# A change to a kernel

A Trainium2 kernel in raw Bass. Each change is traced through the code before it is run; then its result is given, and at the end why.

## The inputs

The reference program's inputs, by name, type and shape:

~~~text
x: float32 [32, 32, 256]
itok_B_0_7: int32 [32]
fside_8xS_0: float32 [8, 32]
L0_cond_weights: float32 [8, 32, 32]
L0_ffn_gate_w: float32 [256, 768]
L0_ffn_up_w: float32 [256, 768]
L0_ffn_down_w: float32 [768, 256]
L0_ffn_gate_scale: float32 [768]
L0_ffn_up_scale: float32 [768]
L0_ffn_down_scale: float32 [256]
~~~

## The kernel

This version passes the check below.

~~~python
from contextlib import ExitStack
import concourse.bass as bass
from concourse import mybir
ALU = mybir.AluOpType
ACT = mybir.ActivationFunctionType
BF16 = mybir.dt.bfloat16
F32 = mybir.dt.float32
F32R = mybir.dt.float32r
I32 = mybir.dt.int32
U32 = mybir.dt.uint32
P = 128
def adaln_ffn(
    nc: bass.Bass,
    x: bass.AP,
    subjects: bass.AP,
    consts: bass.AP,
    weights: bass.AP,
    down_scale: bass.AP,
    out: bass.AP,
):
    B, C, T = out.shape
    D = C
    N = 8
    J = P // C
    G = B // J
    KC = T // P
    IC = weights.shape[0]
    HALVES = 2
    TOK = B * D // HALVES
    GH = G // HALVES
    GU = 2 * KC * P
    WCOL = GU + T
    STEPS = IC * HALVES
    LAG = 2
    SLOTS = 4
    BITS = 3
    PAIRS = N // 2
    EARLY = ((0, KC * P), (KC * P, GU), (GU, WCOL))
    LAST = 2
    LO_ROW = 32
    BR = LO_ROW + N
    WARM = (10, 2, 1)
    STEP = [(i, n) for i in range(IC - 3) for n in range(HALVES)] + [(i, n) for n in range(HALVES)
                                                                     for i in range(IC - 3, IC)]
    HALF_DONE = [max(s for s, (_, m) in enumerate(STEP) if m == n) for n in range(HALVES)]
    assert TOK == 512 and B * C == G * P and weights.shape[2] == WCOL
    EXPONENT = 0x7F800000
    HALF_MORE = 0x00400000
    LEAST = 1.5 * 2.0 ** -6
    SHIFT = 2.0 ** (23 - 3)
    BIAS = N * D
    SCALES = BIAS + D
    CONSTS = SCALES + 2 * IC
    FLAT = G
    out_rows = out.rearrange("(g j) c t -> (j c) g t", j=J)
    with ExitStack() as ctx:
        def sb(name, shape, dt=F32):
            return ctx.enter_context(nc.sbuf_tensor(name, shape, dt))
        def ps(name, shape):
            return ctx.enter_context(nc.psum_tensor(name, shape, F32))
        def sem(name):
            return ctx.enter_context(nc.semaphore(name))
        x_sb = sb("x_sb", [P, G, T])
        subj_i = sb("subj_i", [P, G + B], I32)
        const_in = sb("const_in", [P, CONSTS])
        cond_rep = const_in[:, 0:BIAS].rearrange("p (q e d) -> p q e d", e=2, d=D)
        bias_in = const_in[0:BR, BIAS:BIAS + D]
        scale_col = const_in[:, SCALES:CONSTS]
        down_sc = sb("down_sc", [P, T])
        w_in = sb("w_in", [P, IC, WCOL])
        w_big = sb("w_big", [P, IC, WCOL])
        w_q = sb("w_q", [P, IC, WCOL], F32R)
        bit_of = sb("bit_of", [P, BITS], I32)
        iota_p = sb("iota_p", [BR, 1])
        big_least = sb("big_least", [P, 1])
        warm = sb("warm", [P, TOK], BF16)
        ones_f = sb("ones_f", [BR, P])
        ones_r = sb("ones_r", [BR, P], F32R)
        pick_b = sb("pick_b", [BR, B])
        tree = sb("tree", [P, HALVES, PAIRS, GH, D])
        cond_bd = sb("cond_bd", [P, G, P])
        bias_r = sb("bias_r", [BR, D], F32R)
        bias_tok = sb("bias_tok", [BR, B, D], F32R)
        h_hi = sb("h_hi", [P, HALVES, KC, TOK], F32R)
        h_lo = sb("h_lo", [P, HALVES, KC, TOK], F32R)
        silu = sb("silu", [P, 2, TOK])
        fuse = sb("fuse", [P, SLOTS, TOK])
        f_hi = sb("f_hi", [P, SLOTS, TOK], F32R)
        f_lo = sb("f_lo", [P, SLOTS, TOK], F32R)
        y_sc = sb("y_sc", [P, G, T])
        res = sb("res", [P, G, T])
        acc = ps("acc", [P, 4, 512])
        gu = ps("gu", [P, 2, 2, 512])
        warm_ps = gu[:, 0, 0]
        bits_ps = gu[:, 1, 1, 0:BITS * G].bitcast(I32).rearrange("p (k g) -> p k g", g=G)
        subj_in = sem("subj_in")
        const_ld = sem("const_ld")
        down_sc_ld = sem("down_sc_ld")
        x_ld = [sem(f"x_ld{n}") for n in range(HALVES)]
        w_ld = [sem(f"w_ld{i}") for i in range(IC)]
        warm_set = sem("warm_set")
        iota_made = sem("iota_made")
        ones_set = sem("ones_set")
        least_set = sem("least_set")
        bit_set = sem("bit_set")
        bd_zeroed = sem("bd_zeroed")
        bits_made = sem("bits_made")
        bias_pick_made = sem("bias_pick_made")
        tree_even = [sem(f"tree_even{n}") for n in range(HALVES)]
        tree_level = [sem(f"tree_level{n}") for n in range(HALVES)]
        cond_placed = [sem(f"cond_placed{n}") for n in range(HALVES)]
        bias_hi_made = sem("bias_hi_made")
        bias_lo_made = sem("bias_lo_made")
        bias_placed = sem("bias_placed")
        ones_made = sem("ones_made")
        h_made = sem("h_made")
        h_hi_made = sem("h_hi_made")
        h_lo_made = sem("h_lo_made")
        quant_power = sem("quant_power")
        quant_big = sem("quant_big")
        quant_sum = sem("quant_sum")
        quant_done = sem("quant_done")
        early_power = sem("early_power")
        early_big = sem("early_big")
        early_sum = sem("early_sum")
        early_done = sem("early_done")
        gate_made = sem("gate_made")
        up_made = sem("up_made")
        silu_made = sem("silu_made")
        fuse_made = sem("fuse_made")
        f_hi_made = sem("f_hi_made")
        f_lo_first = sem("f_lo_first")
        f_lo_pool = sem("f_lo_pool")
        f_lo_last = sem("f_lo_last")
        down_made = sem("down_made")
        y_made = sem("y_made")
        y_scaled = sem("y_scaled")
        res_dve = sem("res_dve")
        res_pool = sem("res_pool")
        stored = sem("stored")
        block = ctx.enter_context(nc.Block())
        def lo_wait(eng, s):
            if s == 0:
                eng.wait_ge(f_lo_first, 1)
            else:
                eng.wait_ge(f_lo_pool, s)
        @block.sync
        def _(sp):
            def load_x(n):
                sp.dma_start(x_sb[:, n * GH:(n + 1) * GH], x[n]).then_inc(x_ld[n], 16)
            def load_w(i):
                sp.dma_start(w_in[:, i], weights[i]).then_inc(w_ld[i], 16)
            load_x(0)
            load_w(0)
            load_x(1)
            for i in range(1, IC):
                load_w(i)
            sp.dma_start(down_sc[:], down_scale.partition_broadcast(P)).then_inc(down_sc_ld, 16)
            for m0, m1, pool_tiles, dve_tiles in ((0, 2, 1, 1), (2, 4, 2, 2), (4, 5, 3, 2), (5, 7, 4, 3), (7, 8, 4, 4)):
                sp.wait_ge(res_pool, pool_tiles)
                sp.wait_ge(res_dve, dve_tiles)
                sp.dma_start(out_rows[:, m0:m1], res[:, m0:m1]).then_inc(stored, 16)
            sp.wait_ge(stored, 16 * 5)
        @block.scalar
        def _(act):
            act.dma_start(subj_i[:], subjects).then_inc(subj_in, 16)
            act.dma_start(const_in[:], consts).then_inc(const_ld, 16)
            def big(i):
                act.wait_ge(quant_power, i)
                nc.scalar.activation(w_big[:, i], w_big[:, i], ACT.Relu, bias=big_least[:],
                                     scale=SHIFT).then_inc(quant_big, 1)
            nc.scalar.preload_act_table(ACT.Silu)
            act.wait_ge(const_ld, 16)
            nc.scalar.copy(bias_r[:], bias_in).then_inc(bias_hi_made, 1)
            nc.scalar.copy(tree[:, 1], cond_rep[:, :, 0].unsqueeze(2).to_broadcast([P, PAIRS, GH, D])
                           ).then_inc(tree_even[1], 1)
            def place(n):
                groups = slice(n * GH, (n + 1) * GH)
                act.wait_ge(tree_level[n], BITS)
                for j in range(0, 2):
                    rows = slice(j * C, (j + 1) * C)
                    nc.scalar.copy(cond_bd[rows, groups, j * D:(j + 1) * D],
                                   tree[rows, n, 0]).then_inc(cond_placed[n], 1)
            act.wait_ge(bd_zeroed, 1)
            place(0)
            place(1)
            act.wait_ge(least_set, 1)
            for n in range(HALVES):
                for k in range(KC):
                    act.wait_ge(h_made, KC * n + k + 1)
                    nc.scalar.copy(h_hi[:, n, k], acc[:, KC * n + k]).then_inc(h_hi_made, 1)
                if n == 0:
                    big(1)
            def silu_of(s):
                act.wait_ge(gate_made, s + 1)
                if s >= 2:
                    act.wait_ge(fuse_made, s - 1)
                i = STEP[s][0]
                nc.scalar.activation(silu[:, s % 2], gu[:, s % 2, 0], ACT.Silu,
                                     scale=scale_col[:, i:i + 1]).then_inc(silu_made, 1)
            def round_of(s, cols, count):
                act.wait_ge(fuse_made, count)
                if s >= SLOTS:
                    act.wait_ge(down_made, s - SLOTS + 1)
                nc.scalar.copy(f_hi[:, s % SLOTS, cols], fuse[:, s % SLOTS, cols]).then_inc(f_hi_made, 1)
            for s in range(STEPS):
                silu_of(s)
                if s == 1:
                    big(2)
                elif s == 2:
                    big(3)
                elif s == 4:
                    big(4)
                elif s == 5:
                    big(5)
                if s < STEPS - 1:
                    round_of(s, slice(0, TOK), s + 1)
            for q in range(LAST):
                round_of(STEPS - 1, slice(q * TOK // LAST, (q + 1) * TOK // LAST), STEPS + q)
        @block.gpsimd
        def _(pool):
            nc.gpsimd.iota(iota_p[0:LO_ROW], [[0, 1]], base=0, channel_multiplier=1,
                           allow_small_or_imprecise_dtypes=True).then_inc(iota_made, 1)
            pool.wait_ge(iota_made, 1)
            nc.gpsimd.iota(iota_p[LO_ROW:BR], [[0, 1]], base=0, channel_multiplier=1,
                           allow_small_or_imprecise_dtypes=True).then_inc(iota_made, 1)
            pool.wait_ge(bias_hi_made, 1)
            nc.gpsimd.tensor_tensor(bias_r[LO_ROW:BR], bias_in[LO_ROW:BR], bias_r[LO_ROW:BR].bitcast(F32),
                                    ALU.subtract).then_inc(bias_lo_made, 1)
            pool.wait_ge(bias_pick_made, 1)
            pool.wait_ge(bias_lo_made, 1)
            for n in range(HALVES):
                batches = slice(n * TOK // D, (n + 1) * TOK // D)
                shape = [BR, TOK // D, D]
                nc.gpsimd.tensor_tensor(bias_tok[:, batches], pick_b[:, batches].unsqueeze(2).to_broadcast(shape),
                                        bias_r[:].bitcast(F32).unsqueeze(1).to_broadcast(shape),
                                        ALU.mult).then_inc(bias_placed, 1)
            for e, (lo, hi) in enumerate(EARLY):
                pool.wait_ge(early_big, 1 + (lo >= GU))
                nc.gpsimd.tensor_tensor(w_in[:, 0, lo:hi], w_in[:, 0, lo:hi], w_big[:, 0, lo:hi],
                                        ALU.add).then_inc(early_sum, 1)
                pool.wait_ge(early_sum, e + 1)
                nc.gpsimd.tensor_tensor(w_q[:, 0, lo:hi], w_in[:, 0, lo:hi], w_big[:, 0, lo:hi],
                                        ALU.subtract).then_inc(early_done, 1)
            for s in range(1, STEPS - 1):
                pool.wait_ge(f_hi_made, s + 1)
                if s >= SLOTS:
                    pool.wait_ge(down_made, s - SLOTS + 1)
                nc.gpsimd.tensor_tensor(f_lo[:, s % SLOTS], fuse[:, s % SLOTS],
                                        f_hi[:, s % SLOTS].bitcast(F32),
                                        ALU.subtract).then_inc(f_lo_pool, 1)
            for m, scaled in ((1, 1), (2, 2), (4, 3), (5, 4)):
                pool.wait_ge(x_ld[m // GH], 16)
                pool.wait_ge(y_scaled, scaled)
                nc.gpsimd.tensor_tensor(res[:, m], y_sc[:, m], x_sb[:, m], ALU.add).then_inc(res_pool, 1)
        @block.vector
        def _(dve):
            def power(i):
                dve.wait_ge(w_ld[i], 16)
                nc.vector.tensor_scalar(w_big[:, i].bitcast(U32), w_in[:, i].bitcast(U32), EXPONENT,
                                        HALF_MORE, ALU.bitwise_and, ALU.bitwise_or).then_inc(quant_power, 1)
            def early(e, lo, hi):
                dve.wait_ge(w_ld[0], 16)
                nc.vector.tensor_scalar(w_big[:, 0, lo:hi].bitcast(U32), w_in[:, 0, lo:hi].bitcast(U32),
                                        EXPONENT, HALF_MORE, ALU.bitwise_and, ALU.bitwise_or
                                        ).then_inc(early_power, 1)
                dve.wait_ge(early_power, e + 1)
                nc.vector.tensor_scalar(w_big[:, 0, lo:hi], w_big[:, 0, lo:hi], LEAST, SHIFT,
                                        ALU.max, ALU.mult).then_inc(early_big, 1)
            def add_big(i):
                dve.wait_ge(quant_big, i)
                nc.vector.scalar_tensor_tensor(w_in[:, i], w_big[:, i], LEAST * SHIFT,
                                               w_in[:, i], ALU.add, ALU.add).then_inc(quant_sum, 1)
            def take_big(i):
                dve.wait_ge(quant_sum, i)
                nc.vector.scalar_tensor_tensor(w_q[:, i], w_in[:, i], LEAST * SHIFT,
                                               w_big[:, i], ALU.subtract, ALU.subtract
                                               ).then_inc(quant_done, 1)
            nc.vector.memset(warm[:].bitcast(U32), 0).then_inc(warm_set, 1)
            nc.vector.memset(ones_f[:], 1.0).then_inc(ones_set, 1)
            nc.vector.memset(big_least[:], -LEAST * SHIFT).then_inc(least_set, 1)
            for k in range(BITS):
                nc.vector.memset(bit_of[:, k:k + 1], 1 << k).then_inc(bit_set, 1)
            nc.vector.memset(cond_bd[:], 0.0).then_inc(bd_zeroed, 1)
            dve.wait_ge(ones_set, 1)
            nc.vector.tensor_copy(ones_r[:], ones_f[:]).then_inc(ones_made, 1)
            dve.wait_ge(subj_in, 16)
            dve.wait_ge(bit_set, BITS)
            nc.vector.tensor_tensor(bits_ps, subj_i[:, 0:G].unsqueeze(1).to_broadcast([P, BITS, G]),
                                    bit_of[:].unsqueeze(2).to_broadcast([P, BITS, G]),
                                    ALU.bitwise_and).then_inc(bits_made, 1)
            dve.wait_ge(iota_made, 2)
            nc.vector.tensor_tensor(pick_b[:], subj_i[0:BR, FLAT:FLAT + B], iota_p[:].to_broadcast([BR, B]),
                                    ALU.is_equal).then_inc(bias_pick_made, 1)
            def select(n):
                groups = slice(n * GH, (n + 1) * GH)
                for k in range(BITS):
                    left = PAIRS >> k
                    if k == 0:
                        dve.wait_ge(tree_even[n], 1)
                        to = tree[:, n]
                        data = cond_rep[:, :, 1].unsqueeze(2).to_broadcast([P, PAIRS, GH, D])
                    else:
                        dve.wait_ge(tree_level[n], k)
                        step = 1 << (k - 1)
                        to = tree[:, n, 0:PAIRS:2 * step]
                        data = tree[:, n, step:PAIRS:2 * step]
                    mask = bits_ps[:, k, groups].unsqueeze(1).unsqueeze(3).to_broadcast([P, left, GH, D])
                    nc.vector.copy_predicated(to, mask, data).then_inc(tree_level[n], 1)
            def place(n):
                groups = slice(n * GH, (n + 1) * GH)
                dve.wait_ge(tree_level[n], BITS)
                for j in range(2, J):
                    rows = slice(j * C, (j + 1) * C)
                    nc.vector.tensor_copy(cond_bd[rows, groups, j * D:(j + 1) * D],
                                          tree[rows, n, 0]).then_inc(cond_placed[n], 1)
            dve.wait_ge(const_ld, 16)
            nc.vector.tensor_copy(tree[:, 0], cond_rep[:, :, 0].unsqueeze(2).to_broadcast([P, PAIRS, GH, D])
                                  ).then_inc(tree_even[0], 1)
            dve.wait_ge(bits_made, 1)
            select(0)
            dve.wait_ge(bd_zeroed, 1)
            place(0)
            early(0, 0, GU)
            select(1)
            place(1)
            early(1, GU, WCOL)
            def rest_of_h(n):
                for k in range(KC):
                    dve.wait_ge(h_hi_made, KC * n + k + 1)
                    nc.vector.tensor_tensor(h_lo[:, n, k], acc[:, KC * n + k], h_hi[:, n, k].bitcast(F32),
                                            ALU.subtract).then_inc(h_lo_made, 1)
            rest_of_h(0)
            power(1)
            rest_of_h(1)
            add_big(1)
            take_big(1)
            def fuse_of(s, cols):
                dve.wait_ge(up_made, s + 1)
                dve.wait_ge(silu_made, s + 1)
                if s >= SLOTS:
                    lo_wait(dve, s - SLOTS)
                i = STEP[s][0]
                nc.vector.scalar_tensor_tensor(
                    fuse[:, s % SLOTS, cols], gu[:, s % 2, 1, cols], scale_col[:, IC + i:IC + i + 1],
                    silu[:, s % 2, cols], ALU.mult, ALU.mult).then_inc(fuse_made, 1)
            def rest_of(s, cols, count):
                dve.wait_ge(f_hi_made, count)
                if s >= SLOTS:
                    dve.wait_ge(down_made, s - SLOTS + 1)
                nc.vector.tensor_tensor(f_lo[:, s % SLOTS, cols], fuse[:, s % SLOTS, cols],
                                        f_hi[:, s % SLOTS, cols].bitcast(F32),
                                        ALU.subtract).then_inc(f_lo_last if s == STEPS - 1 else f_lo_first, 1)
            whole = slice(0, TOK)
            def scale_y(m0, m1):
                col = (m0 % 2) * T
                nc.vector.tensor_tensor(y_sc[:, m0:m1],
                                        acc[:, m0 // 2, col:col + (m1 - m0) * T].rearrange("p (m t) -> p m t", t=T),
                                        down_sc[:].unsqueeze(1).to_broadcast([P, m1 - m0, T]),
                                        ALU.mult).then_inc(y_scaled, 1)
            def add_x(m, count):
                dve.wait_ge(y_scaled, count)
                nc.vector.tensor_tensor(res[:, m], y_sc[:, m], x_sb[:, m], ALU.add).then_inc(res_dve, 1)
            for s in range(STEPS - 1):
                fuse_of(s, whole)
                if s == 0:
                    power(2)
                    rest_of(0, whole, 1)
                elif s == 1:
                    power(3)
                    add_big(2)
                elif s == 2:
                    take_big(2)
                    add_big(3)
                elif s == 3:
                    take_big(3)
                    power(4)
                elif s == 4:
                    power(5)
                    add_big(4)
                elif s == 5:
                    take_big(4)
                    add_big(5)
                elif s == 6:
                    take_big(5)
            dve.wait_ge(down_sc_ld, 16)
            for n in range(HALVES):
                dve.wait_ge(x_ld[n], 16)
            dve.wait_ge(down_made, HALF_DONE[0] + 1)
            scale_y(0, 2)
            scale_y(2, 4)
            add_x(0, 1)
            pieces = [slice(q * TOK // LAST, (q + 1) * TOK // LAST) for q in range(LAST)]
            for q in range(LAST):
                fuse_of(STEPS - 1, pieces[q])
            for q in range(LAST):
                rest_of(STEPS - 1, pieces[q], STEPS + q)
            add_x(3, 2)
            dve.wait_ge(y_made, 2)
            scale_y(4, 5)
            scale_y(5, 6)
            dve.wait_ge(y_made, 4)
            scale_y(6, 8)
            add_x(6, 5)
            add_x(7, 5)
        @block.tensor
        def _(pe):
            def keep_warm(count):
                for _ in range(count):
                    nc.tensor.matmul(warm_ps, warm[:, 0:P], warm[:], start=True, stop=True)
            pe.wait_ge(warm_set, 1)
            keep_warm(WARM[0])
            pe.wait_ge(tree_level[0], 1)
            keep_warm(WARM[1])
            pe.wait_ge(tree_level[0], BITS)
            keep_warm(WARM[2])
            for n in range(HALVES):
                pe.wait_ge(cond_placed[n], J)
                pe.wait_ge(x_ld[n], 16)
                for k in range(KC):
                    bank = acc[:, KC * n + k]
                    for g in range(GH):
                        nc.tensor.matmul(bank[:, g * P:(g + 1) * P], x_sb[:, n * GH + g, k * P:(k + 1) * P],
                                         cond_bd[:, n * GH + g], start=(g == 0), stop=False,
                                         skip_group_check=True)
                    if k == 0:
                        pe.wait_ge(ones_made, 1)
                        pe.wait_ge(bias_placed, n + 1)
                    nc.tensor.matmul(bank, ones_r[:], bias_tok[:, n * TOK // D:(n + 1) * TOK // D],
                                     start=False, stop=True, skip_group_check=True).then_inc(h_made, 1)
            GU_ORDER = (((0, 0), (1, 0), (0, 1), (1, 1)), ((0, 0), (0, 1), (1, 0), (1, 1)))
            def gate_up(s):
                i, n = STEP[s]
                if s >= 2:
                    pe.wait_ge(silu_made, s - 1)
                if i == 0:
                    pe.wait_ge(early_done, 1)
                else:
                    pe.wait_ge(quant_done, i)
                for v, part in GU_ORDER[s < 2]:
                    h, h_sem = ((h_hi, h_hi_made), (h_lo, h_lo_made))[v]
                    if part == 1 and v == 0 and i == 0:
                        pe.wait_ge(early_done, 2)
                    if part == 1 and v == 0 and s >= 2:
                        pe.wait_ge(fuse_made, s - 1)
                    for k in range(KC):
                        if s < 2:
                            pe.wait_ge(h_sem, KC * n + k + 1)
                        col = (part * KC + k) * P
                        last = nc.tensor.matmul(gu[:, s % 2, part], w_q[:, i, col:col + P], h[:, n, k],
                                                start=(v == 0 and k == 0), stop=(v == 1 and k == KC - 1))
                    if v == 1:
                        last.then_inc((gate_made, up_made)[part], 1)
            def down_tile(s, v, m):
                i, n = STEP[s]
                tile = n * GH + m
                return nc.tensor.matmul(acc[:, tile // 2, (tile % 2) * T:(tile % 2 + 1) * T],
                                        (f_hi, f_lo)[v][:, s % SLOTS, m * P:(m + 1) * P], w_q[:, i, GU:WCOL],
                                        start=(i == 0 and v == 0 and tile % 2 == 0),
                                        stop=(i == IC - 1 and v == 1), skip_group_check=True)
            def down(s):
                i, n = STEP[s]
                if i == 0:
                    pe.wait_ge(early_done, 3)
                pe.wait_ge(f_hi_made, s + 1)
                for m in range(GH):
                    down_tile(s, 0, m)
                lo_wait(pe, s)
                for m in range(GH):
                    last = down_tile(s, 1, m)
                last.then_inc(down_made, 1)
            for s in range(STEPS):
                gate_up(s)
                if s >= LAG:
                    down(s - LAG)
            down(STEPS - 2)
            for q in range(LAST):
                pe.wait_ge(f_hi_made, STEPS + q)
                for m in range(q * GH // LAST, (q + 1) * GH // LAST):
                    down_tile(STEPS - 1, 0, m)
                pe.wait_ge(f_lo_last, q + 1)
                for m in range(q * GH // LAST, (q + 1) * GH // LAST):
                    down_tile(STEPS - 1, 1, m).then_inc(y_made, 1)
def _layouts(inputs):
    import numpy as np
    x = np.asarray(inputs["x"])
    subjects = np.asarray(inputs["itok_B_0_7"]).reshape(-1)
    bias = np.asarray(inputs["fside_8xS_0"])
    cond = np.asarray(inputs["L0_cond_weights"])
    gate, up, down = (np.asarray(inputs[f"L0_ffn_{n}_w"]) for n in ("gate", "up", "down"))
    scales = [np.asarray(inputs[f"L0_ffn_{n}_scale"]) for n in ("gate", "up")]
    b, c, t = x.shape
    n, _, d = cond.shape
    j = P // c
    g = b // j
    kc, ic = t // P, gate.shape[1] // P
    halves = x.reshape(2, g // 2, j, c, t).transpose(0, 2, 3, 1, 4).reshape(2, P, g // 2, t)
    own = np.repeat(subjects.reshape(g, j).T, c, axis=0)
    subj = np.concatenate([own, np.tile(subjects[None], (P, 1))], axis=1)
    cond_rows = np.tile(cond.transpose(1, 0, 2).reshape(c, n * d), (j, 1))
    bias_rows = np.zeros((P, d), bias.dtype)
    bias_rows[0:n] = bias
    bias_rows[32:32 + n] = bias
    scale_cols = np.concatenate([s.reshape(ic, P).T for s in scales], axis=1)
    consts = np.concatenate([cond_rows, bias_rows, scale_cols], axis=1)
    parts = [w.reshape(kc, P, ic, P).transpose(2, 1, 0, 3).reshape(ic, P, kc * P) for w in (gate, up)]
    weights = np.concatenate([*parts, down.reshape(ic, P, t)], axis=2)
    return {"x": halves, "subjects": subj, "consts": consts, "weights": weights,
            "down_scale": np.asarray(inputs["L0_ffn_down_scale"])}
def kernel(**inputs):
    import numpy as _np
    import concourse.bacc as _bacc
    from concourse import mybir as _mybir
    from concourse.bass_utils import run_bass_kernel_spmd as _run
    nc = _bacc.Bacc("TRN2", target_bir_lowering=False, num_devices=1)
    arrays, args = {}, []
    for name, a in _layouts(inputs).items():
        a = _np.ascontiguousarray(a)
        arrays[f"in_{name}_dram"] = a
        args.append(nc.dram_tensor(f"in_{name}_dram", a.shape, _mybir.dt.from_np(a.dtype), kind="ExternalInput").ap())
    shape = _np.asarray(inputs["x"]).shape
    args.append(nc.dram_tensor("out_0_dram", shape, _mybir.dt.float32, kind="ExternalOutput").ap())
    adaln_ffn(nc, *args)
    r = _run(nc, [arrays], core_ids=[0])
    return r.results[0]["out_0_dram"]
~~~

## The check

Each version is built for the chip and then run in the instruction-level simulator with its race detector on. The run must end, and the outputs must be finite and agree with the reference within bounds. A version can fail by a data race, a semaphore race, a deadlock, NaN or inf, wrong values, a read of memory that it has not written, or a refusal by the build. The simulator fills memory that was never written with NaN and refuses most reads of bytes that still belong to an earlier tile.

## Change 1, to the kernel above

~~~diff
--- before.py
+++ after.py
@@ -35,18 +35,16 @@
     SLOTS = 4
     BITS = 3
     PAIRS = N // 2
-    EARLY = ((0, KC * P), (KC * P, GU), (GU, WCOL))
     LAST = 2
     LO_ROW = 32
-    BR = LO_ROW + N
-    WARM = (10, 2, 1)
+    WARM = (8, 2, 1, 1)
     STEP = [(i, n) for i in range(IC - 3) for n in range(HALVES)] + [(i, n) for n in range(HALVES)
                                                                      for i in range(IC - 3, IC)]
     HALF_DONE = [max(s for s, (_, m) in enumerate(STEP) if m == n) for n in range(HALVES)]
     assert TOK == 512 and B * C == G * P and weights.shape[2] == WCOL
     EXPONENT = 0x7F800000
-    HALF_MORE = 0x00400000
-    LEAST = 1.5 * 2.0 ** -6
+    LEAST = 2.0 ** -6
+    BELOW = 1.0 - 2.0 ** -15
     SHIFT = 2.0 ** (23 - 3)
     BIAS = N * D
     SCALES = BIAS + D
@@ -64,35 +62,36 @@
         subj_i = sb("subj_i", [P, G + B], I32)
         const_in = sb("const_in", [P, CONSTS])
         cond_rep = const_in[:, 0:BIAS].rearrange("p (q e d) -> p q e d", e=2, d=D)
-        bias_in = const_in[0:BR, BIAS:BIAS + D]
+        bias_in = const_in[:, BIAS:BIAS + D]
         scale_col = const_in[:, SCALES:CONSTS]
         down_sc = sb("down_sc", [P, T])
         w_in = sb("w_in", [P, IC, WCOL])
         w_big = sb("w_big", [P, IC, WCOL])
         w_q = sb("w_q", [P, IC, WCOL], F32R)
         bit_of = sb("bit_of", [P, BITS], I32)
-        iota_p = sb("iota_p", [BR, 1])
+        iota_p = sb("iota_p", [P, 1])
         big_least = sb("big_least", [P, 1])
-        warm = sb("warm", [P, TOK], BF16)
-        ones_f = sb("ones_f", [BR, P])
-        ones_r = sb("ones_r", [BR, P], F32R)
-        pick_b = sb("pick_b", [BR, B])
-        tree = sb("tree", [P, HALVES, PAIRS, GH, D])
+        warm = sb("warm", [P, P], BF16)
+        ones_f = sb("ones_f", [P, P])
+        ones_r = sb("ones_r", [P, P], F32R)
+        pick_b = sb("pick_b", [P, B])
         cond_bd = sb("cond_bd", [P, G, P])
-        bias_r = sb("bias_r", [BR, D], F32R)
-        bias_tok = sb("bias_tok", [BR, B, D], F32R)
+        bits_sb = sb("bits_sb", [P, BITS - 1, G], I32)
+        bias_r = sb("bias_r", [P, D], F32R)
+        bias_tok = sb("bias_tok", [P, B, D], F32R)
         h_hi = sb("h_hi", [P, HALVES, KC, TOK], F32R)
         h_lo = sb("h_lo", [P, HALVES, KC, TOK], F32R)
         silu = sb("silu", [P, 2, TOK])
-        fuse = sb("fuse", [P, SLOTS, TOK])
         f_hi = sb("f_hi", [P, SLOTS, TOK], F32R)
         f_lo = sb("f_lo", [P, SLOTS, TOK], F32R)
         y_sc = sb("y_sc", [P, G, T])
         res = sb("res", [P, G, T])
         acc = ps("acc", [P, 4, 512])
         gu = ps("gu", [P, 2, 2, 512])
+        gu_flat = gu.rearrange("p s w c -> p (s w c)")
         warm_ps = gu[:, 0, 0]
-        bits_ps = gu[:, 1, 1, 0:BITS * G].bitcast(I32).rearrange("p (k g) -> p k g", g=G)
+        tree = [gu_flat[:, at:at + 512].rearrange("p (q g d) -> p q g d", g=GH, d=D) for at in (512 + 256, 3 * 512)]
+        bits = [acc[:, 3, 0:G].bitcast(I32), bits_sb[:, 0], bits_sb[:, 1]]
         subj_in = sem("subj_in")
         const_ld = sem("const_ld")
         down_sc_ld = sem("down_sc_ld")
@@ -118,20 +117,16 @@
         h_lo_made = sem("h_lo_made")
         quant_power = sem("quant_power")
         quant_big = sem("quant_big")
-        quant_sum = sem("quant_sum")
-        quant_done = sem("quant_done")
-        early_power = sem("early_power")
-        early_big = sem("early_big")
-        early_sum = sem("early_sum")
-        early_done = sem("early_done")
+        sum_dve = sem("sum_dve")
+        sum_pool = sem("sum_pool")
+        quant_dve = sem("quant_dve")
+        quant_pool = sem("quant_pool")
         gate_made = sem("gate_made")
         up_made = sem("up_made")
         silu_made = sem("silu_made")
         fuse_made = sem("fuse_made")
         f_hi_made = sem("f_hi_made")
-        f_lo_first = sem("f_lo_first")
-        f_lo_pool = sem("f_lo_pool")
-        f_lo_last = sem("f_lo_last")
+        f_lo_made = sem("f_lo_made")
         down_made = sem("down_made")
         y_made = sem("y_made")
         y_scaled = sem("y_scaled")
@@ -139,21 +134,28 @@
         res_pool = sem("res_pool")
         stored = sem("stored")
         block = ctx.enter_context(nc.Block())
-        def lo_wait(eng, s):
-            if s == 0:
-                eng.wait_ge(f_lo_first, 1)
-            else:
-                eng.wait_ge(f_lo_pool, s)
+        GATE = KC * P
+        BIGS = ((0, 0, GU), (1, 0, WCOL), (0, GU, WCOL)) + tuple((i, 0, WCOL) for i in range(2, IC))
+        DVE_PIECES = ((0, 0, GATE), (0, GU, WCOL), (2, 0, WCOL), (1, GU, WCOL))
+        POOL_PIECES = ((0, GATE, GU), (1, 0, GU)) + tuple((i, 0, WCOL) for i in range(3, IC))
+        def big_count(i, lo):
+            return 1 + [b for b, (t, l, h) in enumerate(BIGS) if t == i and l <= lo < h][0]
+        def wait_quant(eng, i, lo):
+            for pieces, done in ((DVE_PIECES, quant_dve), (POOL_PIECES, quant_pool)):
+                for e, (t, l, h) in enumerate(pieces):
+                    if t == i and l <= lo < h:
+                        eng.wait_ge(done, e + 1)
         @block.sync
         def _(sp):
             def load_x(n):
                 sp.dma_start(x_sb[:, n * GH:(n + 1) * GH], x[n]).then_inc(x_ld[n], 16)
             def load_w(i):
                 sp.dma_start(w_in[:, i], weights[i]).then_inc(w_ld[i], 16)
+            sp.dma_start(const_in[:], consts).then_inc(const_ld, 16)
             load_x(0)
-            load_w(0)
+            load_w(1)
             load_x(1)
-            for i in range(1, IC):
+            for i in range(2, IC):
                 load_w(i)
             sp.dma_start(down_sc[:], down_scale.partition_broadcast(P)).then_inc(down_sc_ld, 16)
             for m0, m1, pool_tiles, dve_tiles in ((0, 2, 1, 1), (2, 4, 2, 2), (4, 5, 3, 2), (5, 7, 4, 3), (7, 8, 4, 4)):
@@ -164,15 +166,17 @@
         @block.scalar
         def _(act):
             act.dma_start(subj_i[:], subjects).then_inc(subj_in, 16)
-            act.dma_start(const_in[:], consts).then_inc(const_ld, 16)
-            def big(i):
-                act.wait_ge(quant_power, i)
-                nc.scalar.activation(w_big[:, i], w_big[:, i], ACT.Relu, bias=big_least[:],
-                                     scale=SHIFT).then_inc(quant_big, 1)
+            act.dma_start(w_in[:, 0], weights[0]).then_inc(w_ld[0], 16)
+            def big(b):
+                i, lo, hi = BIGS[b]
+                act.wait_ge(quant_power, 1 + max(i, 0 if b == 0 else 1))
+                nc.scalar.activation(w_big[:, i, lo:hi], w_big[:, i, lo:hi], ACT.Relu, bias=big_least[:],
+                                     scale=BELOW * SHIFT).then_inc(quant_big, 1)
             nc.scalar.preload_act_table(ACT.Silu)
             act.wait_ge(const_ld, 16)
-            nc.scalar.copy(bias_r[:], bias_in).then_inc(bias_hi_made, 1)
-            nc.scalar.copy(tree[:, 1], cond_rep[:, :, 0].unsqueeze(2).to_broadcast([P, PAIRS, GH, D])
+            nc.scalar.copy(tree[0][:, 2:PAIRS], cond_rep[:, 2:PAIRS, 0].unsqueeze(2).to_broadcast([P, 2, GH, D])
+                           ).then_inc(tree_even[0], 1)
+            nc.scalar.copy(tree[1], cond_rep[:, :, 0].unsqueeze(2).to_broadcast([P, PAIRS, GH, D])
                            ).then_inc(tree_even[1], 1)
             def place(n):
                 groups = slice(n * GH, (n + 1) * GH)
@@ -180,17 +184,21 @@
                 for j in range(0, 2):
                     rows = slice(j * C, (j + 1) * C)
                     nc.scalar.copy(cond_bd[rows, groups, j * D:(j + 1) * D],
-                                   tree[rows, n, 0]).then_inc(cond_placed[n], 1)
+                                   tree[n][rows, 0]).then_inc(cond_placed[n], 1)
+            def high_of_h(n, k):
+                act.wait_ge(h_made, KC * n + k + 1)
+                nc.scalar.copy(h_hi[:, n, k], acc[:, KC * n + k]).then_inc(h_hi_made, 1)
             act.wait_ge(bd_zeroed, 1)
+            act.wait_ge(least_set, 1)
             place(0)
+            big(0)
+            high_of_h(0, 0)
+            big(1)
             place(1)
-            act.wait_ge(least_set, 1)
-            for n in range(HALVES):
-                for k in range(KC):
-                    act.wait_ge(h_made, KC * n + k + 1)
-                    nc.scalar.copy(h_hi[:, n, k], acc[:, KC * n + k]).then_inc(h_hi_made, 1)
-                if n == 0:
-                    big(1)
+            high_of_h(0, 1)
+            big(2)
+            high_of_h(1, 0)
+            high_of_h(1, 1)
             def silu_of(s):
                 act.wait_ge(gate_made, s + 1)
                 if s >= 2:
@@ -202,83 +210,68 @@
                 act.wait_ge(fuse_made, count)
                 if s >= SLOTS:
                     act.wait_ge(down_made, s - SLOTS + 1)
-                nc.scalar.copy(f_hi[:, s % SLOTS, cols], fuse[:, s % SLOTS, cols]).then_inc(f_hi_made, 1)
+                nc.scalar.copy(f_hi[:, s % SLOTS, cols], gu[:, s % 2, 1, cols]).then_inc(f_hi_made, 1)
             for s in range(STEPS):
                 silu_of(s)
-                if s == 1:
-                    big(2)
-                elif s == 2:
-                    big(3)
-                elif s == 4:
-                    big(4)
-                elif s == 5:
-                    big(5)
+                if s < 2:
+                    big(s + 3)
+                elif s in (3, 4):
+                    big(s + 2)
                 if s < STEPS - 1:
                     round_of(s, slice(0, TOK), s + 1)
             for q in range(LAST):
                 round_of(STEPS - 1, slice(q * TOK // LAST, (q + 1) * TOK // LAST), STEPS + q)
         @block.gpsimd
         def _(pool):
-            nc.gpsimd.iota(iota_p[0:LO_ROW], [[0, 1]], base=0, channel_multiplier=1,
+            nc.gpsimd.iota(iota_p[:], [[0, 1]], base=0, channel_multiplier=1,
                            allow_small_or_imprecise_dtypes=True).then_inc(iota_made, 1)
             pool.wait_ge(iota_made, 1)
-            nc.gpsimd.iota(iota_p[LO_ROW:BR], [[0, 1]], base=0, channel_multiplier=1,
+            nc.gpsimd.iota(iota_p[LO_ROW:2 * LO_ROW], [[0, 1]], base=0, channel_multiplier=1,
                            allow_small_or_imprecise_dtypes=True).then_inc(iota_made, 1)
+            pool.wait_ge(iota_made, 2)
+            pool.wait_ge(const_ld, 16)
+            nc.gpsimd.tensor_copy(bias_r[:], bias_in).then_inc(bias_hi_made, 1)
             pool.wait_ge(bias_hi_made, 1)
-            nc.gpsimd.tensor_tensor(bias_r[LO_ROW:BR], bias_in[LO_ROW:BR], bias_r[LO_ROW:BR].bitcast(F32),
-                                    ALU.subtract).then_inc(bias_lo_made, 1)
+            nc.gpsimd.tensor_tensor(bias_r[LO_ROW:2 * LO_ROW], bias_in[LO_ROW:2 * LO_ROW],
+                                    bias_r[LO_ROW:2 * LO_ROW].bitcast(F32), ALU.subtract).then_inc(bias_lo_made, 1)
             pool.wait_ge(bias_pick_made, 1)
             pool.wait_ge(bias_lo_made, 1)
             for n in range(HALVES):
                 batches = slice(n * TOK // D, (n + 1) * TOK // D)
-                shape = [BR, TOK // D, D]
+                shape = [P, TOK // D, D]
                 nc.gpsimd.tensor_tensor(bias_tok[:, batches], pick_b[:, batches].unsqueeze(2).to_broadcast(shape),
                                         bias_r[:].bitcast(F32).unsqueeze(1).to_broadcast(shape),
                                         ALU.mult).then_inc(bias_placed, 1)
-            for e, (lo, hi) in enumerate(EARLY):
-                pool.wait_ge(early_big, 1 + (lo >= GU))
-                nc.gpsimd.tensor_tensor(w_in[:, 0, lo:hi], w_in[:, 0, lo:hi], w_big[:, 0, lo:hi],
-                                        ALU.add).then_inc(early_sum, 1)
-                pool.wait_ge(early_sum, e + 1)
-                nc.gpsimd.tensor_tensor(w_q[:, 0, lo:hi], w_in[:, 0, lo:hi], w_big[:, 0, lo:hi],
-                                        ALU.subtract).then_inc(early_done, 1)
-            for s in range(1, STEPS - 1):
-                pool.wait_ge(f_hi_made, s + 1)
-                if s >= SLOTS:
-                    pool.wait_ge(down_made, s - SLOTS + 1)
-                nc.gpsimd.tensor_tensor(f_lo[:, s % SLOTS], fuse[:, s % SLOTS],
-                                        f_hi[:, s % SLOTS].bitcast(F32),
-                                        ALU.subtract).then_inc(f_lo_pool, 1)
+            for e, (i, lo, hi) in enumerate(POOL_PIECES):
+                pool.wait_ge(quant_big, big_count(i, lo))
+                nc.gpsimd.tensor_tensor(w_in[:, i, lo:hi], w_in[:, i, lo:hi], w_big[:, i, lo:hi],
+                                        ALU.add).then_inc(sum_pool, 1)
+                pool.wait_ge(sum_pool, e + 1)
+                nc.gpsimd.tensor_tensor(w_q[:, i, lo:hi], w_in[:, i, lo:hi], w_big[:, i, lo:hi],
+                                        ALU.subtract).then_inc(quant_pool, 1)
             for m, scaled in ((1, 1), (2, 2), (4, 3), (5, 4)):
                 pool.wait_ge(x_ld[m // GH], 16)
                 pool.wait_ge(y_scaled, scaled)
                 nc.gpsimd.tensor_tensor(res[:, m], y_sc[:, m], x_sb[:, m], ALU.add).then_inc(res_pool, 1)
         @block.vector
         def _(dve):
-            def power(i):
+            def power(i, lo=0, hi=WCOL):
                 dve.wait_ge(w_ld[i], 16)
-                nc.vector.tensor_scalar(w_big[:, i].bitcast(U32), w_in[:, i].bitcast(U32), EXPONENT,
-                                        HALF_MORE, ALU.bitwise_and, ALU.bitwise_or).then_inc(quant_power, 1)
-            def early(e, lo, hi):
-                dve.wait_ge(w_ld[0], 16)
-                nc.vector.tensor_scalar(w_big[:, 0, lo:hi].bitcast(U32), w_in[:, 0, lo:hi].bitcast(U32),
-                                        EXPONENT, HALF_MORE, ALU.bitwise_and, ALU.bitwise_or
-                                        ).then_inc(early_power, 1)
-                dve.wait_ge(early_power, e + 1)
-                nc.vector.tensor_scalar(w_big[:, 0, lo:hi], w_big[:, 0, lo:hi], LEAST, SHIFT,
-                                        ALU.max, ALU.mult).then_inc(early_big, 1)
-            def add_big(i):
-                dve.wait_ge(quant_big, i)
-                nc.vector.scalar_tensor_tensor(w_in[:, i], w_big[:, i], LEAST * SHIFT,
-                                               w_in[:, i], ALU.add, ALU.add).then_inc(quant_sum, 1)
-            def take_big(i):
-                dve.wait_ge(quant_sum, i)
-                nc.vector.scalar_tensor_tensor(w_q[:, i], w_in[:, i], LEAST * SHIFT,
-                                               w_big[:, i], ALU.subtract, ALU.subtract
-                                               ).then_inc(quant_done, 1)
+                nc.vector.tensor_scalar(w_big[:, i, lo:hi].bitcast(U32), w_in[:, i, lo:hi].bitcast(U32), EXPONENT,
+                                        0, ALU.bitwise_and, ALU.bitwise_or).then_inc(quant_power, 1)
+            def add_big(e):
+                i, lo, hi = DVE_PIECES[e]
+                dve.wait_ge(quant_big, big_count(i, lo))
+                nc.vector.tensor_tensor(w_in[:, i, lo:hi], w_in[:, i, lo:hi], w_big[:, i, lo:hi],
+                                        ALU.add).then_inc(sum_dve, 1)
+            def take_big(e):
+                i, lo, hi = DVE_PIECES[e]
+                dve.wait_ge(sum_dve, e + 1)
+                nc.vector.tensor_tensor(w_q[:, i, lo:hi], w_in[:, i, lo:hi], w_big[:, i, lo:hi],
+                                        ALU.subtract).then_inc(quant_dve, 1)
             nc.vector.memset(warm[:].bitcast(U32), 0).then_inc(warm_set, 1)
             nc.vector.memset(ones_f[:], 1.0).then_inc(ones_set, 1)
-            nc.vector.memset(big_least[:], -LEAST * SHIFT).then_inc(least_set, 1)
+            nc.vector.memset(big_least[:], LEAST * SHIFT).then_inc(least_set, 1)
             for k in range(BITS):
                 nc.vector.memset(bit_of[:, k:k + 1], 1 << k).then_inc(bit_set, 1)
             nc.vector.memset(cond_bd[:], 0.0).then_inc(bd_zeroed, 1)
@@ -286,26 +279,28 @@
             nc.vector.tensor_copy(ones_r[:], ones_f[:]).then_inc(ones_made, 1)
             dve.wait_ge(subj_in, 16)
             dve.wait_ge(bit_set, BITS)
-            nc.vector.tensor_tensor(bits_ps, subj_i[:, 0:G].unsqueeze(1).to_broadcast([P, BITS, G]),
-                                    bit_of[:].unsqueeze(2).to_broadcast([P, BITS, G]),
+            nc.vector.tensor_tensor(bits[0], subj_i[:, 0:G], bit_of[:, 0:1].to_broadcast([P, G]),
+                                    ALU.bitwise_and).then_inc(bits_made, 1)
+            nc.vector.tensor_tensor(bits_sb[:], subj_i[:, 0:G].unsqueeze(1).to_broadcast([P, BITS - 1, G]),
+                                    bit_of[:, 1:BITS].unsqueeze(2).to_broadcast([P, BITS - 1, G]),
                                     ALU.bitwise_and).then_inc(bits_made, 1)
             dve.wait_ge(iota_made, 2)
-            nc.vector.tensor_tensor(pick_b[:], subj_i[0:BR, FLAT:FLAT + B], iota_p[:].to_broadcast([BR, B]),
+            nc.vector.tensor_tensor(pick_b[:], subj_i[:, FLAT:FLAT + B], iota_p[:].to_broadcast([P, B]),
                                     ALU.is_equal).then_inc(bias_pick_made, 1)
             def select(n):
                 groups = slice(n * GH, (n + 1) * GH)
                 for k in range(BITS):
                     left = PAIRS >> k
                     if k == 0:
-                        dve.wait_ge(tree_even[n], 1)
-                        to = tree[:, n]
+                        dve.wait_ge(tree_even[n], 2 - n)
+                        to = tree[n]
                         data = cond_rep[:, :, 1].unsqueeze(2).to_broadcast([P, PAIRS, GH, D])
                     else:
                         dve.wait_ge(tree_level[n], k)
                         step = 1 << (k - 1)
-                        to = tree[:, n, 0:PAIRS:2 * step]
-                        data = tree[:, n, step:PAIRS:2 * step]
-                    mask = bits_ps[:, k, groups].unsqueeze(1).unsqueeze(3).to_broadcast([P, left, GH, D])
+                        to = tree[n][:, 0:PAIRS:2 * step]
+                        data = tree[n][:, step:PAIRS:2 * step]
+                    mask = bits[k][:, groups].unsqueeze(1).unsqueeze(3).to_broadcast([P, left, GH, D])
                     nc.vector.copy_predicated(to, mask, data).then_inc(tree_level[n], 1)
             def place(n):
                 groups = slice(n * GH, (n + 1) * GH)
@@ -313,44 +308,42 @@
                 for j in range(2, J):
                     rows = slice(j * C, (j + 1) * C)
                     nc.vector.tensor_copy(cond_bd[rows, groups, j * D:(j + 1) * D],
-                                          tree[rows, n, 0]).then_inc(cond_placed[n], 1)
+                                          tree[n][rows, 0]).then_inc(cond_placed[n], 1)
             dve.wait_ge(const_ld, 16)
-            nc.vector.tensor_copy(tree[:, 0], cond_rep[:, :, 0].unsqueeze(2).to_broadcast([P, PAIRS, GH, D])
+            nc.vector.tensor_copy(tree[0][:, 0:2], cond_rep[:, 0:2, 0].unsqueeze(2).to_broadcast([P, 2, GH, D])
                                   ).then_inc(tree_even[0], 1)
-            dve.wait_ge(bits_made, 1)
+            dve.wait_ge(bits_made, 2)
             select(0)
             dve.wait_ge(bd_zeroed, 1)
             place(0)
-            early(0, 0, GU)
+            power(0)
+            power(1)
             select(1)
             place(1)
-            early(1, GU, WCOL)
+            add_big(0)
+            take_big(0)
             def rest_of_h(n):
                 for k in range(KC):
                     dve.wait_ge(h_hi_made, KC * n + k + 1)
                     nc.vector.tensor_tensor(h_lo[:, n, k], acc[:, KC * n + k], h_hi[:, n, k].bitcast(F32),
                                             ALU.subtract).then_inc(h_lo_made, 1)
             rest_of_h(0)
-            power(1)
             rest_of_h(1)
-            add_big(1)
-            take_big(1)
+            power(2)
             def fuse_of(s, cols):
                 dve.wait_ge(up_made, s + 1)
                 dve.wait_ge(silu_made, s + 1)
-                if s >= SLOTS:
-                    lo_wait(dve, s - SLOTS)
                 i = STEP[s][0]
                 nc.vector.scalar_tensor_tensor(
-                    fuse[:, s % SLOTS, cols], gu[:, s % 2, 1, cols], scale_col[:, IC + i:IC + i + 1],
+                    gu[:, s % 2, 1, cols], gu[:, s % 2, 1, cols], scale_col[:, IC + i:IC + i + 1],
                     silu[:, s % 2, cols], ALU.mult, ALU.mult).then_inc(fuse_made, 1)
             def rest_of(s, cols, count):
                 dve.wait_ge(f_hi_made, count)
                 if s >= SLOTS:
                     dve.wait_ge(down_made, s - SLOTS + 1)
-                nc.vector.tensor_tensor(f_lo[:, s % SLOTS, cols], fuse[:, s % SLOTS, cols],
+                nc.vector.tensor_tensor(f_lo[:, s % SLOTS, cols], gu[:, s % 2, 1, cols],
                                         f_hi[:, s % SLOTS, cols].bitcast(F32),
-                                        ALU.subtract).then_inc(f_lo_last if s == STEPS - 1 else f_lo_first, 1)
+                                        ALU.subtract).then_inc(f_lo_made, 1)
             whole = slice(0, TOK)
             def scale_y(m0, m1):
                 col = (m0 % 2) * T
@@ -364,25 +357,21 @@
             for s in range(STEPS - 1):
                 fuse_of(s, whole)
                 if s == 0:
-                    power(2)
-                    rest_of(0, whole, 1)
+                    add_big(1)
+                    take_big(1)
+                elif s == 2:
+                    take_big(2)
+                elif s == 3:
+                    add_big(3)
+                    take_big(3)
+                rest_of(s, whole, s + 1)
+                if s == 0:
+                    power(3)
                 elif s == 1:
-                    power(3)
                     add_big(2)
                 elif s == 2:
-                    take_big(2)
-                    add_big(3)
-                elif s == 3:
-                    take_big(3)
                     power(4)
-                elif s == 4:
                     power(5)
-                    add_big(4)
-                elif s == 5:
-                    take_big(4)
-                    add_big(5)
-                elif s == 6:
-                    take_big(5)
             dve.wait_ge(down_sc_ld, 16)
             for n in range(HALVES):
                 dve.wait_ge(x_ld[n], 16)
@@ -407,13 +396,12 @@
         def _(pe):
             def keep_warm(count):
                 for _ in range(count):
-                    nc.tensor.matmul(warm_ps, warm[:, 0:P], warm[:], start=True, stop=True)
+                    nc.tensor.matmul(warm_ps, warm[:], warm[:].unsqueeze(1).to_broadcast([P, TOK // P, P]), start=True, stop=True)
             pe.wait_ge(warm_set, 1)
             keep_warm(WARM[0])
-            pe.wait_ge(tree_level[0], 1)
-            keep_warm(WARM[1])
-            pe.wait_ge(tree_level[0], BITS)
-            keep_warm(WARM[2])
+            for k in range(BITS):
+                pe.wait_ge(tree_level[0], k + 1)
+                keep_warm(WARM[k + 1])
             for n in range(HALVES):
                 pe.wait_ge(cond_placed[n], J)
                 pe.wait_ge(x_ld[n], 16)
@@ -433,16 +421,13 @@
                 i, n = STEP[s]
                 if s >= 2:
                     pe.wait_ge(silu_made, s - 1)
-                if i == 0:
-                    pe.wait_ge(early_done, 1)
-                else:
-                    pe.wait_ge(quant_done, i)
+                wait_quant(pe, i, 0)
                 for v, part in GU_ORDER[s < 2]:
                     h, h_sem = ((h_hi, h_hi_made), (h_lo, h_lo_made))[v]
                     if part == 1 and v == 0 and i == 0:
-                        pe.wait_ge(early_done, 2)
+                        wait_quant(pe, i, GATE)
                     if part == 1 and v == 0 and s >= 2:
-                        pe.wait_ge(fuse_made, s - 1)
+                        pe.wait_ge(f_lo_made, s - 1)
                     for k in range(KC):
                         if s < 2:
                             pe.wait_ge(h_sem, KC * n + k + 1)
@@ -460,12 +445,11 @@
                                         stop=(i == IC - 1 and v == 1), skip_group_check=True)
             def down(s):
                 i, n = STEP[s]
-                if i == 0:
-                    pe.wait_ge(early_done, 3)
+                wait_quant(pe, i, GU)
                 pe.wait_ge(f_hi_made, s + 1)
                 for m in range(GH):
                     down_tile(s, 0, m)
-                lo_wait(pe, s)
+                pe.wait_ge(f_lo_made, s + 1)
                 for m in range(GH):
                     last = down_tile(s, 1, m)
                 last.then_inc(down_made, 1)
@@ -478,7 +462,7 @@
                 pe.wait_ge(f_hi_made, STEPS + q)
                 for m in range(q * GH // LAST, (q + 1) * GH // LAST):
                     down_tile(STEPS - 1, 0, m)
-                pe.wait_ge(f_lo_last, q + 1)
+                pe.wait_ge(f_lo_made, STEPS + q)
                 for m in range(q * GH // LAST, (q + 1) * GH // LAST):
                     down_tile(STEPS - 1, 1, m).then_inc(y_made, 1)
 def _layouts(inputs):
~~~

### Trace

1. The hunks, in order.
   - Constants: `EARLY`, `BR`, `HALF_MORE` go. `WARM` gets four entries, `LEAST` becomes 2^-6, and `BELOW` is new.
   - Buffers: bias and iota tiles grow to 128 rows. SBUF `tree` and `fuse` go. `tree` moves into `gu` PSUM, and `bits` is split between acc bank 3 and `bits_sb`.
   - Semaphores: `sum_*` and `quant_*` per engine replace the early/quant set, and one `f_lo_made` replaces three.
   - Helpers: `BIGS`, `DVE_PIECES`, `POOL_PIECES`, `wait_quant`.
   - Sync: loads consts. Scalar: loads weights[0].
   - Scalar: new order of `big`, and `round_of` reads `gu[:, s % 2, 1]`.
   - Pool: bias copy, its quant pieces, no f_lo work.
   - Vector: new `power`, add/take pieces, in-place `fuse_of`, `rest_of` at every step.
   - Tensor: broadcast warm operand, new waits.

2. Sizes. `range(0, 2)` plus `range(2, J)` and TOK = 512 fit C = D = 32, J = 4, B = 32, G = 8, GH = 4, T = 256, KC = 2. `big(5)` in the old code gives IC = 6. So GATE = 256, GU = 512, WCOL = 768, STEPS = 12. STEP is (0,0),(0,1),(1,0),(1,1),(2,0),(2,1),(3,0),(4,0),(5,0),(3,1),(4,1),(5,1). Two SBUF buffers are removed and only small ones grow, so no space sum is needed.

3. Tree layout. `gu_flat` offsets 768..1279 are gu bank 1 columns 256..511 (q 0,1) and bank 2 columns 0..255 (q 2,3); `tree[1]` is bank 3. Do the two initial writers collide? DVE writes `tree[0][:, 0:2]` in bank 1 and ACT writes `2:PAIRS` in bank 2: different banks. Warm matmuls stay in bank 0. ACT then fills `tree[1]` in bank 3 while DVE selects in banks 1 and 2 and reads bits from acc bank 3. Closed.

4. Does a select take two PSUM inputs? At k = 0 the mask is acc PSUM and the data is `cond_rep` in SBUF. At k = 1, 2 the mask is `bits_sb` and the data is the PSUM tree. The Trainium skill's PSUM page allows at most one PSUM tensor input on VectorE; each select meets that. The destination in PSUM is four-byte. `dve.wait_ge(tree_even[n], 2 - n)` needs both increments for n = 0 and one for n = 1, each equal to the total.

5. Placement: ACT reads rows 0..63 of the tree and DVE reads rows 64..127, so different quadrants of the bank. The PE overwrites gu banks 1 to 3 (the tree) only after both `cond_placed[n]` waits, and acc bank 3 (bits) only after `cond_placed[1]`, which follows `select(1)`. Closed.

6. Bias rows. `const_in` is fully loaded, with zeros outside rows 0..7 and 32..39. The second iota rewrites rows 32..63 with 0..31, ordered by `pool.wait_ge(iota_made, 1)`, and DVE waits for 2. The copy to `bias_r` covers all 128 rows; the low part follows `bias_hi_made`. Rows with zero bias give zero whatever the pick says. All 128 rows of `ones_r` are written. Closed.

7. Quantisation. `w_big` holds E = 2^e; Relu gives 2^20·(E(1 − 2^-15) + 2^-6). For e = -6 it is 2^15 − 0.5, with spacing 2^-9; adding less than 2^-5 stays below 2^15. For e = -5 it is 49151 with spacing 2^-8, as 3 mantissa bits need. Does a negative weight fall below the binade? 2^14 − 2^(e+5) must exceed 2^(e+1), true to e = 8. Ties: for e ≥ -5 the count is 2^23 − 256 + 2^(17−e), even; for e = -10 it is 2^19 − 16, even; lower exponents cannot tie. A zero weight gives 2^14. The values match the old rounding.

8. `big` waits: b = 0 waits power 1, b = 1 waits 2, b = 2 waits 2, b = 3..6 wait 3..6. ACT calls 0, 1, 2 early, then 3, 4 at s = 0, 1 and 5, 6 at s = 3, 4. `big_count` gives (0,0)→1, (0,512)→3, (2,0)→4, (1,512)→2, (0,256)→1, (1,0)→2, (3,0)→5, and then 6 and 7. These match.

9. `wait_quant`: i = 0 takes dve 1, pool 1, dve 2; i = 1 takes pool 2 and, for down, dve 4; i = 2 takes dve 3; i = 3..5 take pool 3..5. Is there a cycle? `big(3)` needs `power(2)`, before the DVE loop. `big(4)` at ACT s = 1 needs `power(3)`, after `rest_of(0)`, whose `f_hi_made` 1 comes from ACT s = 0. `big(5)` needs `power(4)`, at DVE s = 2, after f_hi 3. `down(2)` needs dve 4, made at DVE s = 3 after `fuse_of(3)`, whose `up_made` 4 comes from `gate_up(3)`, earlier on PE. No cycle.

10. Slot reuse. The PE rewrites part 1 after `pe.wait_ge(f_lo_made, s - 1)`, so `rest_of(s - 2)` has read it. At s = 2 that is 1, at s = 6 it is 5, at s = 11 it is 10. Part 0 waits `silu_made` s − 1. `rest_of(11)` and `round_of(11)` wait `down_made` 8 for slot 3. `down(10)` waits f_lo 11, and the tail waits 12 and 13. Good.

11. In-place fuse in ordinary steps. `fuse_of(s)` writes gu[s % 2, 1]; ACT copies that bank after `fuse_made` s + 1; DVE's next touch of the bank is `rest_of`, after `f_hi_made` s + 1. The DVE work in between is add/take in SBUF. ACT's next silu reads a part 0 bank. Serialized.

12. The last step is split: `LAST = 2`, pieces 0..255 and 256..511 of gu[:, 1, 1], one 2 KiB bank. DVE issues `for q in range(LAST): fuse_of(STEPS - 1, pieces[q])`. Piece 0 raises `fuse_made` to 12. ACT's `round_of(..., STEPS + q)` waits 12 with q = 0 and reads `gu[:, s % 2, 1, cols]`, columns 0..255. Is DVE held meanwhile? Piece 1 waits only `up_made` 12 and `silu_made` 12, both already met. So DVE reads and writes columns 256..511 of the bank while ACT reads columns 0..255, on all four quadrants, with no wait ordering them.

13. Do disjoint columns rescue it? The PSUM page states that two engines in one bank and quadrant collide whether they touch the same bytes or disjoint columns, reads against reads included. Previously ACT read SBUF `fuse`, so the question did not arise. A second instance follows: `rest_of` piece 0 waits `f_hi_made` 12 while ACT goes on to copy piece 1 of the same bank once `fuse_made` is 13.

14. Remaining places. The warm operand `[P, 4, 128]` streams 512 columns into 512, as `bias_tok` does in three dimensions. `WARM[k + 1]` reaches index 3 of four. The tail's `scale_y(4, 5)` reads acc bank 2 after `y_made` 2 while PE writes bank 3. Closed.

15. Weighing. Arithmetic, counts and slot reuse close. What remains is the unordered ACT read against DVE read/write in gu bank 3 at the last step, first met at `fuse_of` piece 1, with the read pair second. The forecast is a PSUM bank conflict; the doubt is whether the detector counts disjoint columns of one bank.

Verdict before the run: it fails with a data race (chance of passing: 30 in 100).

### Result

The version failed with a data race.

~~~text
PsumBankConflict: PSUM bank conflict (core 0): Activation READ(gu) and the earlier DVE WRITE(gu) both use PSUM bank 7, partitions 0-31, and nothing orders them: the earlier instruction is DVE instruction #67 and engine Activation is only synchronized with DVE instructions through #66.
Prior Instruction I-380 : DVE TensorScalarPtr wait:S[silu_made]>=12 out=[dt.float32@gu_set+1792:[[2048, 128], [1, 256]]] in=[dt.float32@gu_set+1792:[[2048, 128], [1, 256]], dt.float32@const_in_set+299:[[300, 128], [1, 1]], dt.float32@silu_set+768:[[1024, 128], [1, 256]]] op0=AluOpType.mult reverse0=False op1=AluOpType.mult reverse1=False apply_transpose=False is_tensor_scalar_addr=False is_scalar_tensor_tensor=True is_tensor_tensor_scan=False negate_second_output=False  update:S[fuse_made]++1
Current Instruction I-180 : ACT TensorCopy wait:S[down_made]>=8 out=[dt.float32r@f_hi_set+1536:[[2048, 128], [1, 256]]] in=[dt.float32@gu_set+1536:[[2048, 128], [1, 256]]]  update:S[f_hi_made]++1
~~~

## Trying a fix

Steps 12 and 13 found it: ACT's read at `gu_set+1536` is piece 0, waiting for `fuse_made` 12 (DVE #66); DVE #67 writes piece 1 at `gu_set+1792`, also bank 7. Both rounds must follow both fuses, and both `rest_of` calls must follow both rounds.

~~~diff
--- before.py
+++ after.py
@@ -221,5 +221,5 @@
                     round_of(s, slice(0, TOK), s + 1)
             for q in range(LAST):
-                round_of(STEPS - 1, slice(q * TOK // LAST, (q + 1) * TOK // LAST), STEPS + q)
+                round_of(STEPS - 1, slice(q * TOK // LAST, (q + 1) * TOK // LAST), STEPS + LAST - 1)
         @block.gpsimd
         def _(pool):
@@ -384,5 +384,5 @@
                 fuse_of(STEPS - 1, pieces[q])
             for q in range(LAST):
-                rest_of(STEPS - 1, pieces[q], STEPS + q)
+                rest_of(STEPS - 1, pieces[q], STEPS + LAST - 1)
             add_x(3, 2)
             dve.wait_ge(y_made, 2)
~~~

`fuse_made` and `f_hi_made` each total 13, the new waits. DVE issues both fuses before the first `rest_of`, so ACT and DVE pass bank 7 once each way without a cycle. Tensor's waits on `f_hi_made` and `f_lo_made` keep their counts, and its tail writes `acc` banks only. The remaining risk is a later fault that the stopped run hid, in the tail's `scale_y` order or the output values; steps 7 and 14 argue against it. Chance of passing: 88 in 100.

The patched version passed the check.

The patch cures the fault: the check passes, though the patched version was not run on a chip. The pass covers both waits together; neither hunk was tested alone. In the last step ACT's first round can no longer overlap DVE's second fuse, nor DVE's first `rest_of` ACT's second round. Writing piece 0 to `gu[:, 0, 1]`, in another bank, could keep those overlaps; no run tested that.

## Why change 1 failed

The rule that decides the case, in the Trainium skill's PSUM page, is per bank and quadrant: two engines must be ordered there even on disjoint columns. A wait that covers one piece therefore does not order the bank. Before the change these lines were protected by `fuse` in SBUF.

A chip would be harmed when the accesses overlap: that page measures `PSUM_COLLISION` and wrong reads for such pairings.

The trace in hindsight. The forecast was right, by the real cause; steps 12 and 13 decided it.

One number is false. Step 7 says "for e = -10 it is 2^19 − 16"; in units of 2^-9 the whole constant also holds 2^14, so the count is 2^23 + 2^19 − 16. It is still even, so the conclusion stands.

The result settles step 15's doubt: the checker does count disjoint columns of one bank. Step 13's second pair was not reported in the failing run; in the patched version `rest_of` waits until both of ACT's copies are done.

To carry over. When an intermediate moves from SBUF into PSUM and is handed between two engines in column pieces, check every access to a piece, read or write, against the other engine's accesses to any other piece in the same bank and quadrant.
